# A change to a kernel

A Trainium2 kernel in Tile. Each change is traced through the code before it is run; then its result is given, and at the end why.

## The reference

~~~python
import numpy as np
import jax
import jax.numpy as jnp
def _softmax(x, axis=-1):
    return jax.nn.softmax(x, axis=axis)
def _gelu(x):
    return jax.nn.gelu(x, approximate=True)
def _silu(x):
    return jax.nn.silu(x)
def _sigmoid(x):
    return jax.nn.sigmoid(x)
def _layernorm(x, axis=-1, eps=1e-05):
    m = jnp.mean(x, axis=axis, keepdims=True)
    v = jnp.var(x, axis=axis, keepdims=True)
    return (x - m) / jnp.sqrt(v + eps)
def _scatter_add(tgt, idx, src, axis=0):
    return tgt.at[idx].add(src)
def _segment_sum(src, seg, n):
    return jax.ops.segment_sum(src, seg, n)
kernel_name = 'mk_gnn_resnorm_d1_gnn_r8_91c47e'
def setup_inputs(seed: int=0):
    np.random.seed(seed)
    _w = jnp.asarray
    def _rec_inputs():
        import jax
        import jax.numpy as jnp
        _gk = jax.random.key(seed)
        x = -0.000202 + 1 * jax.random.normal(jax.random.fold_in(_gk, 1), (6250, 128), jnp.float32)
        _s = jax.random.randint(jax.random.fold_in(_gk, 2), (50000,), 0, 6250, jnp.int32)
        _d = jax.random.randint(jax.random.fold_in(_gk, 3), (50000,), 0, 6250, jnp.int32)
        _loop = jnp.arange(6250, dtype=jnp.int32)
        src = jnp.concatenate([_s, _d, _loop])
        dst = jnp.concatenate([_d, _s, _loop])
        _o = jnp.argsort(dst, stable=True)
        src = src[_o]
        dst = dst[_o]
        edge_attr_64 = 4.13306e-05 + 1.00011 * jax.random.normal(jax.random.fold_in(_gk, 11), (106250, 64), jnp.float32)
        edge_weight = jax.random.uniform(jax.random.fold_in(_gk, 13), (106250,), jnp.float32, 0.0, 999.999)
        node_vec = jax.random.uniform(jax.random.fold_in(_gk, 14), (6250,), jnp.float32, 0.0, 999.994)
        return (x, src, dst, edge_attr_64, edge_weight, node_vec)
    x, src, dst, edge_attr_64, edge_weight, node_vec = _rec_inputs()
    def _L0_gnn_setup():
        import math
        import jax, jax.numpy as jnp
        import numpy as np
        N, E, D, MSG, TDIM, H = (6250, 125000, 128, 64, 32, 2)
        ED = MSG + TDIM
        def _transformer_conv(h, edge_attr, src, dst, Wq, bq, Wk, bk, Wv, bv, We, Ws, bs):
            n = h.shape[0]
            C = Wq.shape[1] // H
            q = (h @ Wq + bq).reshape(n, H, C)
            k = (h @ Wk + bk).reshape(n, H, C)
            v = (h @ Wv + bv).reshape(n, H, C)
            e = (edge_attr @ We).reshape(-1, H, C)
            kj = k[src] + e
            alpha = jnp.einsum('ehc,ehc->eh', q[dst], kj) / jnp.sqrt(jnp.asarray(C, h.dtype))
            amax = jax.lax.stop_gradient(jax.ops.segment_max(alpha, dst, num_segments=n))
            ex = jnp.exp(alpha - amax[dst])
            den = jax.ops.segment_sum(ex, dst, num_segments=n)
            a = ex / den[dst]
            out = jax.ops.segment_sum((v[src] + e) * a[:, :, None], dst, num_segments=n)
            return out.reshape(n, H * C) + h @ Ws + bs
        key = jax.random.key(seed)
        ks = jax.random.split(key, 32)
        f32 = jnp.float32
        nrm = lambda k, shp, s=1.0: jax.random.normal(k, shp, f32) * s
        x = nrm(ks[0], (N, D))
        last_update = jax.random.uniform(ks[1], (N,), f32, 0.0, 1000.0)
        edge_index = jax.random.randint(ks[2], (2, E), 0, N, dtype=jnp.int32)
        t = jax.random.uniform(ks[3], (E,), f32, 0.0, 1000.0)
        msg = nrm(ks[4], (E, MSG))
        s_in = 1.0 / math.sqrt(D)
        s_ed = 1.0 / math.sqrt(ED)
        def conv_params(kbase):
            kk = jax.random.split(kbase, 9)
            return dict(Wq=nrm(kk[0], (D, D), s_in), bq=jnp.zeros((D,), f32), Wk=nrm(kk[1], (D, D), s_in), bk=jnp.zeros((D,), f32), Wv=nrm(kk[2], (D, D), s_in), bv=jnp.zeros((D,), f32), We=nrm(kk[3], (ED, D), s_ed), Ws=nrm(kk[4], (D, D), s_in), bs=jnp.zeros((D,), f32))
        p1 = conv_params(ks[5])
        p2 = conv_params(ks[6])
        inp = {'x': x, 'last_update': last_update, 'edge_index': edge_index, 't': t, 'msg': msg, 'time_w': nrm(ks[7], (TDIM,)), 'time_b': nrm(ks[8], (TDIM,), 0.1), 'bn_g': jnp.ones((D,), f32), 'bn_b': jnp.zeros((D,), f32)}
        for name, p in (('1', p1), ('2', p2)):
            for k2, v2 in p.items():
                inp[k2 + name] = v2
        return inp
    _L0_gnn_all = _L0_gnn_setup()
    _L0_gnn_in = {k: v for k, v in _L0_gnn_all.items() if k in ('time_w', 'time_b', 'Wq1', 'bq1', 'Wk1', 'bk1', 'Wv1', 'bv1', 'We1', 'Ws1', 'bs1', 'Wq2', 'bq2', 'Wk2', 'bk2', 'Wv2', 'bv2', 'We2', 'Ws2', 'bs2', 'bn_g', 'bn_b')}
    del _L0_gnn_all
    return {'x': x, 'src': src, 'dst': dst, 'edge_attr_64': edge_attr_64, 'edge_weight': edge_weight, 'node_vec': node_vec, 'L0_gnn_time_w': _L0_gnn_in['time_w'], 'L0_gnn_time_b': _L0_gnn_in['time_b'], 'L0_gnn_Wq1': _L0_gnn_in['Wq1'], 'L0_gnn_bq1': _L0_gnn_in['bq1'], 'L0_gnn_Wk1': _L0_gnn_in['Wk1'], 'L0_gnn_bk1': _L0_gnn_in['bk1'], 'L0_gnn_Wv1': _L0_gnn_in['Wv1'], 'L0_gnn_bv1': _L0_gnn_in['bv1'], 'L0_gnn_We1': _L0_gnn_in['We1'], 'L0_gnn_Ws1': _L0_gnn_in['Ws1'], 'L0_gnn_bs1': _L0_gnn_in['bs1'], 'L0_gnn_Wq2': _L0_gnn_in['Wq2'], 'L0_gnn_bq2': _L0_gnn_in['bq2'], 'L0_gnn_Wk2': _L0_gnn_in['Wk2'], 'L0_gnn_bk2': _L0_gnn_in['bk2'], 'L0_gnn_Wv2': _L0_gnn_in['Wv2'], 'L0_gnn_bv2': _L0_gnn_in['bv2'], 'L0_gnn_We2': _L0_gnn_in['We2'], 'L0_gnn_Ws2': _L0_gnn_in['Ws2'], 'L0_gnn_bs2': _L0_gnn_in['bs2'], 'L0_gnn_bn_g': _L0_gnn_in['bn_g'], 'L0_gnn_bn_b': _L0_gnn_in['bn_b']}
def reference(x, src, dst, edge_attr_64, edge_weight, node_vec, L0_gnn_time_w, L0_gnn_time_b, L0_gnn_Wq1, L0_gnn_bq1, L0_gnn_Wk1, L0_gnn_bk1, L0_gnn_Wv1, L0_gnn_bv1, L0_gnn_We1, L0_gnn_Ws1, L0_gnn_bs1, L0_gnn_Wq2, L0_gnn_bq2, L0_gnn_Wk2, L0_gnn_bk2, L0_gnn_Wv2, L0_gnn_bv2, L0_gnn_We2, L0_gnn_Ws2, L0_gnn_bs2, L0_gnn_bn_g, L0_gnn_bn_b):
    import jax
    import jax.numpy as jnp
    def _L0_gnn_ref(x, last_update, edge_index, t, msg, time_w, time_b, Wq1, bq1, Wk1, bk1, Wv1, bv1, We1, Ws1, bs1, Wq2, bq2, Wk2, bk2, Wv2, bv2, We2, Ws2, bs2, bn_g, bn_b):
        import math
        import jax, jax.numpy as jnp
        import numpy as np
        N, E, D, MSG, TDIM, H = (6250, 125000, 128, 64, 32, 2)
        ED = MSG + TDIM
        def _transformer_conv(h, edge_attr, src, dst, Wq, bq, Wk, bk, Wv, bv, We, Ws, bs):
            n = h.shape[0]
            C = Wq.shape[1] // H
            q = (h @ Wq + bq).reshape(n, H, C)
            k = (h @ Wk + bk).reshape(n, H, C)
            v = (h @ Wv + bv).reshape(n, H, C)
            e = (edge_attr @ We).reshape(-1, H, C)
            kj = k[src] + e
            alpha = jnp.einsum('ehc,ehc->eh', q[dst], kj) / jnp.sqrt(jnp.asarray(C, h.dtype))
            amax = jax.lax.stop_gradient(jax.ops.segment_max(alpha, dst, num_segments=n))
            ex = jnp.exp(alpha - amax[dst])
            den = jax.ops.segment_sum(ex, dst, num_segments=n)
            a = ex / den[dst]
            out = jax.ops.segment_sum((v[src] + e) * a[:, :, None], dst, num_segments=n)
            return out.reshape(n, H * C) + h @ Ws + bs
        src, dst = (edge_index[0], edge_index[1])
        rel_t = last_update[src] - t
        rel_t_enc = jnp.cos(rel_t[:, None] * time_w[None, :] + time_b)
        edge_attr = jnp.concatenate([rel_t_enc, msg], axis=-1)
        h = _transformer_conv(x, edge_attr, src, dst, Wq1, bq1, Wk1, bk1, Wv1, bv1, We1, Ws1, bs1)
        mu = h.mean(axis=0)
        var = ((h - mu) ** 2).mean(axis=0)
        h = (h - mu) / jnp.sqrt(var + 1e-05) * bn_g + bn_b
        h = jax.nn.relu(h)
        return _transformer_conv(h, edge_attr, src, dst, Wq2, bq2, Wk2, bk2, Wv2, bv2, We2, Ws2, bs2)
    edge_index = jnp.stack([src, dst])
    x = _layernorm(x + _L0_gnn_ref(x, node_vec, edge_index, edge_weight, edge_attr_64, L0_gnn_time_w, L0_gnn_time_b, L0_gnn_Wq1, L0_gnn_bq1, L0_gnn_Wk1, L0_gnn_bk1, L0_gnn_Wv1, L0_gnn_bv1, L0_gnn_We1, L0_gnn_Ws1, L0_gnn_bs1, L0_gnn_Wq2, L0_gnn_bq2, L0_gnn_Wk2, L0_gnn_bk2, L0_gnn_Wv2, L0_gnn_bv2, L0_gnn_We2, L0_gnn_Ws2, L0_gnn_bs2, L0_gnn_bn_g, L0_gnn_bn_b), axis=-1)
    return x
~~~

## The kernel

This version passes the check below. Parts that the changes do not touch are left out, as marked.

~~~python
from contextlib import ExitStack
import concourse.bass as bass
import concourse.tile as tile
from concourse import mybir
from concourse._compat import with_exitstack
F32 = mybir.dt.float32
I32 = mybir.dt.int32
AF = mybir.ActivationFunctionType
OP = mybir.AluOpType
AX = mybir.AxisListType
P = 128
D = 128
H = 2
C = D // H
# ... lines 15 to 17 left out
GT = 4
GE = GT * P
# ... lines 20 to 34 left out
T = 8
CE = T * P
NN = P // H
NC = 105
EW = ED + 1
MID = P // 2 - 1
BITS = 8
EC = ED + 2 * BITS
# ... lines 43 to 50 stand in the diff
    nc = tc.nc
    N = x.shape[0]
    E = src.shape[0]
    NB = -(-N // P)
    NP = NB * P
    NF = N // P
    NR = N - NF * P
    EP = next(p for p in range(P, 0, -1) if E % p == 0)
    EC = E // EP
    G = E // GE + NB
    const = ctx.enter_context(tc.tile_pool(name="const", bufs=1))
    dram = ctx.enter_context(tc.tile_pool(name="dram", bufs=1, space=bass.MemoryType.DRAM))
# ... lines 63 to 71 left out
    nc.gpsimd.iota(jp, pattern=[[1, P]], base=0, channel_multiplier=-1)
    ident = const.tile([P, P], F32, name="ident")
    nc.vector.tensor_scalar(ident, jp, 0.0, None, op0=OP.is_equal)
    before = const.tile([P, P], F32, name="before")
    nc.vector.tensor_scalar(before, jp, 0.0, None, op0=OP.is_gt)
    ones = const.tile([P, P], F32, name="ones")
    nc.vector.memset(ones, 1.0)
    row = const.tile([P, 1], F32, name="row")
    nc.gpsimd.iota(row, pattern=[[0, 1]], base=0, channel_multiplier=1, allow_small_or_imprecise_dtypes=True)
# ... lines 81 to 84 left out
        nc.sync.dma_start(t, bass.AP(tensor=ap.tensor, offset=ap.offset, ap=[[0, P], [1, n]]))
# ... lines 86 to 146 left out
    with tc.tile_pool(name="ow", bufs=2) as ow, tc.tile_pool(name="ops", bufs=1, space=bass.MemoryType.PSUM) as ops:
# ... lines 148 to 168 left out
        nc.gpsimd.iota(gi, pattern=[[1, G]], base=0, channel_multiplier=0, allow_small_or_imprecise_dtypes=True)
# ... lines 170 to 173 left out
        rows = const.tile([P, G], I32, name="rows")
        nc.vector.tensor_scalar(rows, blk, float(P), row, op0=OP.mult, op1=OP.add)
# ... lines 176 to 194 left out
    def project(c, b0, n, hT, kv_d, qt_d, work, psum):
        wq, bqs, wkvs, bkvs, _ = wt[c]
# ... lines 197 to 212 left out
    with tc.tile_pool(name="pw", bufs=2) as pw, tc.tile_pool(name="pps", bufs=2, space=bass.MemoryType.PSUM) as pps:
        for b0 in range(0, NB, 4):
            n = min(4, NB - b0)
            pt = pps.tile([P, GE], F32, name="pt")
# ... lines 217 to 223 left out
    with tc.tile_pool(name="rw", bufs=3) as rwp:
# ... lines 225 to 238 left out
    srcs = const.tile([P, G, GT], I32, name="srcs")
# ... lines 240 to 337 left out
                keep = work.tile([P, H], F32, name="keep")
# ... lines 339 to 345 left out
                    pp = p_pt.tile([P, GT, P], F32, name="pp")
                    for t in range(GT):
                        nc.tensor.transpose(pp[:, t, :], s[:, h, t * P:(t + 1) * P], ident)
                    pt = work.tile([P, GT, P], F32, name="pt")
# ... lines 350 to 374 left out
    with ExitStack() as bs:
        one = bs.enter_context(tc.tile_pool(name="bn1", bufs=1))
        pw = bs.enter_context(tc.tile_pool(name="bnw", bufs=2))
        pps = bs.enter_context(tc.tile_pool(name="bnp", bufs=2, space=bass.MemoryType.PSUM))
        hT = one.tile([P, NP], F32, name="hT")
        for b0 in range(0, NB, 4):
# ... lines 381 to 384 left out
            pt = pps.tile([P, GE], F32, name="pt")
# ... lines 386 to 391 left out
        nc.vector.tensor_scalar(hT, hT, mu, None, op0=OP.subtract)
# ... lines 393 to 398 left out
        scale = one.tile([P, 1], F32, name="scale")
        nc.vector.reciprocal(scale, std)
        nc.vector.tensor_mul(scale, scale, bng)
        for b0 in range(0, NB, 4):
# ... lines 403 to 407 left out
    with tc.tile_pool(name="ln", bufs=2) as ln:
        nb = 7
        for b0 in range(0, NB, nb):
# ... lines 411 to 428 left out
            full = min(n, NF - b0)
# ... lines 430 to 435 left out
def load_features(nc, pl, mw, x, node_vec):
    N = x.shape[0]
    NF = N // P
    NR = N - NF * P
    xall = pl.xall = pl.hT[:, :NF * D].rearrange("p (b d) -> p b d", d=D)
    pl.cuts = list(zip(range(0, NF, 12), [*range(12, NF, 12), NF]))
    for b0, b1 in pl.cuts:
# ... lines 443 to 450 left out
def pass_features(nc, pl, mw, dram, N):
    NF = pl.xall.shape[1]
    pl.xv_d = dram.tile([N, 1 + D], F32, name="xv_d")
    rows = mw.tile([P, NF, 1 + D], F32, name="fxrows", bufs=1)
    nc.vector.tensor_copy(rows[:, :, 0], pl.times)
    to = pl.xv_d[:NF * P, :].rearrange("(p b) d -> p b d", b=NF)
    for i, (b0, b1) in enumerate(pl.cuts):
# ... lines 458 to 462 left out
def room(nc, pl, const, c, w, brief=None):
# ... lines 464 to 468 left out
    pl.raw[c] = (wq, wk, web, bq, bk)
    pl.web[c] = web
    pl.ws[c] = ws
# ... lines 472 to 480 left out
    nc.sync.dma_start(t, bass.AP(tensor=ap.tensor, offset=ap.offset, ap=[[0, P], [1, n]]))
    return t
def load_others(nc, pl, const, conv2, bn_g, bn_b):
    for i, (to, ap) in enumerate(pl.later):
# ... lines 485 to 487 left out
    pl.bs2 = broadcast(nc, const, "fbs2", conv2["bs"], D)
    yield
    pl.bng = load_column(nc.sync, const, "fbng", bn_g)
    pl.bnb = load_column(nc.sync, const, "fbnb", bn_b)
    yield
def matrices(nc, pl, c, const, bank, brief=None):
    wq, wk, web, bq, bk = pl.raw[c]
    turned = []
    for i, w in enumerate((wq, wk, web)):
        pt = bank()
# ... lines 498 to 508 left out
    for i, kt in enumerate((wkt, wett)):
        for h in range(H):
# ... lines 511 to 515 left out
            pb = bank()
# ... lines 517 to 523 left out
def codes(nc, pl, const, mw, bank):
# ... lines 525 to 530 left out
    pt = bank()
    nc.tensor.transpose(pt, cn, pl.ident)
    pl.code = const.tile([P, P], F32, name="fcode")
    nc.vector.tensor_copy(pl.code, pt)
def tables(nc, pl, c, fT, b0, work, bank):
    o = work.tile([P, GE, H, 3 - c], F32, name="fo", tag="fo", bufs=1)
    for i, (a, b) in enumerate(pl.mats[c]):
        pg = bank()
        nc.tensor.matmul(pg, a, fT, start=True, stop=True)
        if i == 2 * H:
            nc.scalar.activation(o[:, :, :, 2], pg[:, :, None].to_broadcast([P, GE, H]), AF.Identity, bias=b)
        elif i < H:
            nc.scalar.activation(o[:, :, i, 0], pg, AF.Identity, bias=b)
        else:
            nc.vector.scalar_tensor_tensor(
                o[:, :, i - H, 1].rearrange("p (b n) -> p b n", n=P), pg.rearrange("p (b n) -> p b n", n=P), b,
# ... lines 547 to 552 stand in the diff
    NF = xall.shape[1]
    nc.vector.memset(xT[:, N:], 0.0)
    lanes = xT[:, :NF * P].rearrange("d (p b) -> d b p", b=NF)
    for b0 in range(0, NF, 4):
        n = min(4, NF - b0)
        px = mp.tile([P, 4, P], F32, name="fpx")
        for i in range(n):
            nc.tensor.transpose(px[:, i], xall[:, b0 + i], pl.ident)
# ... lines 561 to 567 left out
def ordered(ctx: ExitStack, tc: tile.TileContext, pl, x, dst, edge_attr_64, conv2, bn_g, bn_b, out):
    nc = tc.nc
    N = x.shape[0]
    E = dst.shape[0]
    NP = pl.NP
    hT = pl.hT
    ident, wv, web, tw, tb = pl.ident, pl.wv, pl.web, pl.tw, pl.tb
    const = ctx.enter_context(tc.tile_pool(name="fconst", bufs=1))
    dram = ctx.enter_context(tc.tile_pool(name="fdram", bufs=1, space=bass.MemoryType.DRAM))
    h_d = dram.tile([N, D], F32, name="h_d")
    hn_d = dram.tile([N, D], F32, name="hn_d")
    at_round = [0]
    stats = const.tile([P, -(-N // GE), 6], F32, name="fstats")
    res_d = dram.tile([NP, D], F32, name="res_d")
# ... lines 582 to 587 stand in the diff
    merged = const.tile([P, 2, 3 * NN, H], F32, name="fmerged")
# ... lines 589 to 598 stand in the diff
        work = cs.enter_context(tc.tile_pool(name=f"fwork{c}", bufs=2))
        small = cs.enter_context(tc.tile_pool(name=f"fsmall{c}", bufs=3))
        lnp = cs.enter_context(tc.tile_pool(name="fln", bufs=2)) if c else None
        p_tr = cs.enter_context(tc.tile_pool(name=f"fp_tr{c}", bufs=3, space=bass.MemoryType.PSUM))
        p_s = cs.enter_context(tc.tile_pool(name=f"fp_s{c}", bufs=3, space=bass.MemoryType.PSUM))
        p_a = cs.enter_context(tc.tile_pool(name=f"fp_a{c}", bufs=1, space=bass.MemoryType.PSUM))
        p_o = cs.enter_context(tc.tile_pool(name=f"fp_o{c}", bufs=1, space=bass.MemoryType.PSUM))
        pl.bank = lambda: p_tr.tile([P, GE], F32, name="fpg", tag="tr")
        together = mybir.DependencyInfo(mybir.DependencyClass.Sync, mybir.DependencyReason.DATA)
        ets = [pl.xT[:EC, i * CE:(i + 1) * CE] for i in range(AHEAD + 2)]
        ch = {}
        norm = [None] * 5
        lot = []
# ... lines 612 to 617 stand in the diff
                tc.add_manual_dep(dma.ins, after.ins.name, together, reason="transfers of a round are issued together")
        def hold(to, ap):
            if holding[0]:
                held.append((to, ap))
            else:
                send(to, ap)
        def transfers(k, after=None):
            for to, ap in held:
                send(to, ap, after)
                after = None
            held.clear()
            if not on(k):
                return
            s = plan(k)
            lo, hi = first(k)
            if k % LOT == 0:
                n = min(LOT, NC - k)
                lot[:] = [nc.sync.alloc_register(name=f"at{c}_{k}_{i}") for i in range(2 * n)]
                nc.sync.load(lot, pl.starts[0:1, 2 * k:2 * (k + n)])
            s.nb = nc.sync.snap(lot[2 * (k % LOT)], min_val=lo, max_val=hi)
            s.edge = load.tile([P, T * (MSG + TD)], F32, name="fedge", bufs=4)
            s.msg = s.edge[:, :T * MSG].rearrange("p (t d) -> p t d", d=MSG)
            s.z = s.edge[:, T * MSG:].rearrange("p (t d) -> p t d", d=TD)
            if c:
                send(s.edge, edge_d[k], after)
# ... lines 643 to 655 stand in the diff
            return ch[k]
# ... lines 657 to 670 stand in the diff
        def on(j):
            return 0 <= j < NC
        def gather(step):
            k, t = queue.pop(0)
            row = nc.gpsimd.indirect_dma_start(
                out=ch[k].f[:, t, (1 if c else 0):1 + D], out_offset=None,
                in_=(h_d if k < RAW else hn_d) if c else pl.xv_d,
                in_offset=bass.IndirectOffsetOnAxis(ap=pl.srcs[:, t, k:k + 1], axis=0))
            if step is not None:
                tc.add_manual_dep(row.ins, step.ins.name, together, reason="gathers keep to the pace of the chunks")
            ch[k].rows.append(row)
        def mark(k):
            nc.vector.memset(ch[k].f[:, :, D + EW:1 + D + EW], 1.0)
        def fetch_whole(k):
# ... lines 685 to 690 stand in the diff
        shape = [P, T, TD]
        turned = []
        def encode(k):
            s = ch[k]
            assert len(s.rows) == T
            arg = work.tile(shape, F32, name="farg")
            rel = work.tile([P, T], F32, name="frel")
# ... lines 698 to 708 left out
        def settle(k):
            s = ch[k]
            nc.vector.tensor_copy(s.f[:, :, 1 + D + TD:D + EW], s.msg)
        def place():
            for k in turned:
                encoded(k)
                hold(edge_d[k], ch[k].edge)
            turned.clear()
        def turn_in(k, u):
            s = ch[k]
            if u == 0:
# ... lines 720 to 726 stand in the diff
                turn = nc.tensor.transpose(px[:, t * P:(t + 1) * P], s.f[:, u * 4 + t, 1:1 + D], ident)
                for row in s.rows if k < NC - 1 else ():
                    tc.add_manual_dep(turn.ins, row.ins.name, together, reason="all rows of a chunk are awaited at once")
                s.rows = []
            tick(turn, u == 1)
            if c and k < RAW:
                nc.scalar.activation(s.ft[:, u * GE:(u + 1) * GE], px, AF.Relu, bias=pl.shift, scale=pl.scale)
            else:
                copy(s.ft[:, u * GE:(u + 1) * GE], px)
            if c:
                return
            pe = p_tr.tile([P, GE], F32, name="fpe", tag="tr")
            for t in range(4):
                turn = nc.tensor.transpose(pe[:EC, t * P:(t + 1) * P], s.f[:, u * 4 + t, 1 + D:], ident)
            tick(turn, True)
            copy(s.et[:, u * GE:(u + 1) * GE], pe[:EC])
            if u:
                hold(et_d[k], s.et)
        def score(k, u):
            s = ch[k]
            if u == 0:
                s.ps = []
            ps = p_s.tile([P, GE], F32, name="fps")
            s.ps.append(ps)
            w = slice(u * GE, (u + 1) * GE)
            tick(nc.tensor.matmul(ps, s.tab[:, :, 0], s.ft[:, w], start=True, stop=False))
            tick(nc.tensor.matmul(ps, s.tab[:EC, :, 1], s.et[:, w], start=False, stop=True), True)
        def lowest(k):
            s = ch[k]
            low = small.tile([P, 2], F32, name="flow")
            for u in range(2):
                nc.vector.tensor_reduce(low[:, u:u + 1], s.ps[u], AX.X, OP.min)
            s.bias = small.tile([P, 1], F32, name="fm")
            nc.vector.tensor_scalar(s.bias, low[:, 0:1], HIGHEST, low[:, 1:2], op0=OP.min, op1=OP.min)
# ... lines 761 to 765 left out
        def turn_weights(k):
            s = ch[k]
            s.pt = work.tile([P, CE], F32, name="fpt")
            for u in range(2):
                pp = p_tr.tile([P, GE], F32, name="fppt", tag="tr")
# ... lines 771 to 774 left out
                last = nc.scalar.copy(s.pt[:, u * GE:(u + 1) * GE], pp)
# ... lines 776 to 793 left out
        def normalise(k):
            rows = ch[k].f[:, :, 1:1 + D]
# ... lines 796 to 815 left out
        def apply(k):
# ... lines 817 to 828 left out
            for h in range(H):
                r = slice(h * C, (h + 1) * C)
                nc.tensor.matmul(po[:NN, 0, r], at[:, 0, :, h], wv[c][:, r], start=True, stop=False)
                last = nc.tensor.matmul(po[:NN, 0, r], at[:, 1, :, h], web[c][:, r], start=False, stop=True)
# ... lines 833 to 872 left out
        def store(j, at, rows, scale):
            o = small.tile([NN, D], F32, name="fout", bufs=5)
            nc.scalar.activation(o, rows, AF.Copy, scale=scale)
            hold(out[bass.ds(at, NN), :] if j < NC - 1 else out[N - NN:N, :], o)
        def pull(gen, n):
            for _ in range(n):
                next(gen, None)
        def encoded(k):
            nc.vector.tensor_copy(ch[k].f[:, :, 1 + D:1 + D + TD], ch[k].z)
# ... lines 882 to 887 stand in the diff
            turn_weights(b)
            place()
            score(y, 1)
            lowest(y)
            finish_turn(a)
            turn_in(z, 0)
            weigh(y)
            turn_in(z, 1)
# ... lines 896 to 908 left out
            apply(b)
            finish(b)
            gather_sums(z, lambda: finish_turn(y))
            apply(y)
# ... lines 913 to 926 stand in the diff
            score(y, 0)
            turn_weights(b)
            score(y, 1)
            lowest(y)
            finish_turn(a)
            turn_in(z, 0)
# ... lines 933 to 958 left out
            apply(z)
            close()
            stores()
            finish(z)
# ... lines 963 to 969 stand in the diff
                if c == 0:
                    if on(k + AHEAD):
                        fetch(k + AHEAD)
                    if k == -3:
# ... lines 974 to 1001 stand in the diff
                    turn_in(k + 1, 1)
                if on(k - 2):
                    apply(k - 2)
                if on(k + 2):
                    settle(k + 2)
                if c == 0 and on(k + 2):
                    encode(k + 2)
                if on(k - 1):
# ... lines 1010 to 1016 stand in the diff
                    regs = [nc.vector.alloc_register(name=f"end{i}") for i in range(2)]
                    nc.vector.load(regs, pl.nbs[0:1, ENDS:NC])
                    ends[:] = [nc.vector.snap(r, min_val=first(ENDS + i)[0], max_val=first(ENDS + i)[1])
                               for i, r in enumerate(regs)]
                if c and on(k):
                    if k < RAW:
                        normalise(k)
                    encoded(k)
                if c and on(k + ahead):
# ... lines 1026 to 1032 left out
    NT = NP // GE
    with tc.tile_pool(name="fpw", bufs=2) as pw:
        with tc.tile_pool(name="ftp", bufs=3, space=bass.MemoryType.PSUM) as mp, tc.manual_schedule():
            turn_features(nc, pl, mp, N)
        def pass_rows(b0):
            r0 = b0 * GE
            n = min(GE, N - r0)
            rows = turned_rows(b0)
            nc.vector.bn_stats(stats[:, b0], hT[:, r0:r0 + n])
# ... lines 1042 to 1077 stand in the diff
                yield from pass_rows(b0)
        with tc.manual_schedule():
            conv(0, rest())
            moments = const.tile([P, 2], F32, name="fmom")
            nc.vector.bn_aggr(moments, stats)
# ... lines 1083 to 1085 left out
            scale = pl.scale = const.tile([P, 1], F32, name="fscale")
            nc.vector.reciprocal(scale, std)
            nc.vector.tensor_mul(scale, scale, pl.bng)
            shift = pl.shift = const.tile([P, 1], F32, name="fshift")
            nc.vector.tensor_mul(shift, scale, moments[:, 0:1])
            nc.vector.tensor_sub(shift, pl.bnb, shift)
            def residual(b0):
                r0 = b0 * GE
                xr = pw.tile([P, 4, D], F32, name="fxr", tag="rows", bufs=3)
                n = min(GE, N - r0)
                full = n // P
                if full:
                    nc.scalar.dma_start(xr[:, :full], x[r0:r0 + full * P, :].rearrange("(b p) d -> p b d", p=P))
                if full < 4:
                    nc.vector.memset(xr[:, full:], 0.0)
                    nc.scalar.dma_start(xr[:n - full * P, full], x[r0 + full * P:N, :])
                yield
                pg = pl.bank().rearrange("p (b d) -> p b d", d=D)
                for i in range(4):
                    nc.tensor.matmul(pg[:, i], hT[:, r0 + i * P:r0 + (i + 1) * P], pl.ws[1], start=True, stop=True)
                nc.vector.tensor_add(xr, xr, pg)
                nc.vector.tensor_add(xr, xr, pl.bs2[:, None, :].to_broadcast([P, 4, D]))
                nc.scalar.dma_start(res_d[r0:r0 + GE, :].rearrange("(b p) d -> p b d", p=P), xr)
            def block(b0):
                res = residual(b0)
                next(res)
                yield from tables(nc, pl, 1, hT[:, b0 * GE:(b0 + 1) * GE], b0, pw, lambda: pl.bank())
                next(res, None)
                yield
# ... lines 1115 to 1143 stand in the diff
    nc = tc.nc
    N = x.shape[0]
    E = src.shape[0]
    step = -(-E // NC)
    keep = ctx.enter_context(tc.tile_pool(name="keep", bufs=1))
    made = ctx.enter_context(tc.tile_pool(name="made", bufs=1, space=bass.MemoryType.DRAM))
    nbs = keep.tile([1, NC], I32, name="nbs")
    starts = keep.tile([1, 2 * NC], I32, name="starts")
    oki = keep.tile([1, 1], I32, name="oki")
    got = Plan()
    with tc.tile_pool(name="plan", bufs=1) as pl, tc.tile_pool(name="planw", bufs=2) as mw, \
            tc.tile_pool(name="planp", bufs=2, space=bass.MemoryType.PSUM) as pp, tc.manual_schedule():
        R = NC - 1
        win = pl.tile([R, P], I32, name="win")
        for r0, r1 in ((0, R // 16 * 16), (R // 16 * 16, R)):
            nc.sync.dma_start(win[r0:r1], bass.AP(tensor=dst.tensor, offset=dst.offset + step * (r0 + 1) - MID,
                                                  ap=[[step, r1 - r0], [1, P]]))
        NP = got.NP = -(-(N + NN) // GE) * GE
        got.hT = keep.tile([P, NP], F32, name="fhT")
        nc.gpsimd.memset(got.hT[:, N:], 0.0)
        got.rest = keep.tile([P, 1 + D], F32, name="fxrest")
        got.raw, got.web, got.ws, got.mats = {}, {}, {}, ([], [])
        got.tab_d = [made.tile([P, NP, H, 3 - c], F32, name=f"tab{c}_d") for c in (0, 1)]
        x0 = pl.tile([P, GE // P, D], F32, name="fx0")
        for i, (to, ap) in enumerate(room(nc, got, keep, 0, conv1, pl)):
# ... lines 1169 to 1171 left out
        got.bs1 = load_column(nc.scalar, keep, "fbs1", conv1["bs"])
# ... lines 1173 to 1177 left out
        got.wv = [keep.tile([P, D], F32, name=f"fwv{c}") for c in (0, 1)]
        got.later = [*room(nc, got, keep, 1, conv2), (got.wv[1], conv2["Wv"])]
        jpp = pl.tile([P, P], I32, name="fjp")
        nc.gpsimd.iota(jpp, pattern=[[1, P]], base=0, channel_multiplier=-1)
        tau_i = pl.tile([P, 1], I32, name="tau_i")
        nc.gpsimd.iota(tau_i, pattern=[[0, 1]], base=step, channel_multiplier=step)
        lane_i = pl.tile([P, 1], I32, name="lane_i")
        nc.gpsimd.iota(lane_i, pattern=[[0, 1]], base=0, channel_multiplier=1)
        ident = got.ident = keep.tile([P, P], F32, name="fident")
        nc.vector.tensor_scalar(ident, jpp, 0.0, None, op0=OP.is_equal)
        nxt = pl.tile([P, NC], F32, name="nxt")
        nc.vector.tensor_scalar(nxt, jpp[:, :NC], 1.0, None, op0=OP.is_equal)
        ones = got.ones = keep.tile([P, P], F32, name="pones")
        nc.vector.memset(ones, 1.0)
        ends = pl.tile([1, 2, NC + 1], F32, name="ends")
        nc.vector.memset(ends[:, 0, NC:], float(N))
        nc.vector.memset(ends[:, 1, NC:], float(E))
        bitm = got.bitm = keep.tile([P, BITS], I32, name="fbitm")
        nc.gpsimd.memset(bitm[:, 0:1], 0)
# ... lines 1197 to 1202 stand in the diff
        cnt = pl.tile([R, 2], F32, name="cnt")
        for i, w in enumerate((slice(0, MID + 1), slice(MID, P))):
            nc.vector.tensor_scalar(eqw[:, w], winf[:, w], winf[:, MID:MID + 1], None, op0=OP.is_equal, op1=OP.add,
                                    accum_out=cnt[:, i:i + 1])
        edge = pl.tile([R, 2], F32, name="edge")
        nc.vector.tensor_scalar(edge[:, 0:1], cnt[:, 0:1], -1.0, 1.0, op0=OP.mult, op1=OP.add)
# ... lines 1209 to 1218 left out
        down_, up, node = (cut[:, i] for i in range(3))
# ... lines 1220 to 1234 left out
        NR = -(-NC // 16) * 16
# ... lines 1236 to 1243 left out
        for flat, dtype in ((src, I32), (dst, I32), (edge_weight, F32)):
            t = pl.tile([NR, T, P], dtype, name=f"rows{len(flats)}")
            nc.gpsimd.indirect_dma_start(
                out=t.rearrange("c t p -> c (t p)"), out_offset=None, in_=flat.rearrange("(e a) -> e a", a=1),
                in_offset=bass.IndirectOffsetOnAxis(ap=at[:NR], axis=0))
# ... lines 1249 to 1253 left out
        def bank():
            return pp.tile([P, P], F32, name="fpt")
        def wide():
            return pp.tile([P, GE], F32, name="fpx")
# ... lines 1258 to 1270 left out
        srcs = got.srcs = keep.tile([P, T, NC], I32, name="fsrcs")
        ew = got.ew = keep.tile([P, T, NC], F32, name="few")
        dsts = got.dsts = keep.tile([P, T, NC], I32, name="fdsts")
        def columns(t, to):
# ... lines 1275 to 1279 left out
            for t0 in range(0, T, 4):
                pt = pp.tile([P, 4, NC], F32, name="fpx")
# ... lines 1282 to 1284 left out
        for _ in matrices(nc, got, 0, keep, bank, pl):
            pass
        codes(nc, got, keep, mw, bank)
        pt = wide()
# ... lines 1289 to 1296 left out
        full = pl.tile([R, 2], F32, name="full")
# ... lines 1298 to 1308 left out
        for _ in first_table:
            pass
        columns(flats[0], srcs)
        for _ in passed:
            pass
        got.tw = broadcast(nc, keep, "ftw", time_w, TD)
        got.tb = broadcast(nc, keep, "ftb", time_b, TD)
        nc.sync.dma_start(got.wv[0], conv1["Wv"])
        pb = pp.tile([1, 1], F32, name="pb", tag="one", bufs=1)
# ... lines 1318 to 1324 left out
    got.nbs, got.starts = nbs, starts
# ... lines 1326 to 1352 left out
~~~

## The check

Each version is built for the chip and then run in the instruction-level simulator with its race detector on. The run must end, and the outputs must be finite and agree with the reference within bounds. A version can fail by a data race, a semaphore race, a deadlock, NaN or inf, wrong values, a read of memory that it has not written, or a refusal by the build. The simulator fills memory that was never written with NaN and refuses most reads of bytes that still belong to an earlier tile. Tile gives a tile its slot at its first write; tiles of one tag take their slots in the order in which the code first writes them, while other ready work may be reordered; a deadlock over slots is found when the kernel is built.

## Change 1, to the kernel above

~~~diff
--- before.py
+++ after.py
@@ -43,8 +43,12 @@
 FW = 1 + D + EC
 APART = 2.0 ** 120
 HIGHEST = 2.0 ** 119
-LG = 10
-STARTS = (*range(0, 91, LG), 96, 100, 103, 104)
+LG = 8
+STARTS = (*range(0, 97, LG), 100, 103, 104)
+LATE = 5
+EARLY = 2
+AHEAD = 4
+RAW = 6
 @with_exitstack
 def general(ctx: ExitStack, tc: tile.TileContext, x, src, dst, edge_attr_64, edge_weight, node_vec,
             time_w, time_b, conv1, conv2, bn_g, bn_b, out):
@@ -547,6 +551,7 @@
                 pl.code[:, None, :].to_broadcast([P, GE // P, P]), op0=OP.add, op1=OP.add)
         if i == len(pl.mats[c]) - 1:
             nc.scalar.dma_start(pl.tab_d[c][:, b0 * GE:(b0 + 1) * GE], o)
+            pl.table = o
         yield
 def turn_features(nc, pl, mp, N):
     xT, xall = pl.xT, pl.xall
@@ -582,6 +587,13 @@
     edge_d = dram.tile([NC, P, T * (MSG + TD)], F32, name="edge_d")
     et_d = dram.tile([NC, EC, CE], F32, name="et_d")
     xT = pl.xT = const.tile([P, NP], F32, name="fxT")
+    feat = ctx.enter_context(tc.tile_pool(name="ffeat", bufs=AHEAD + 2))
+    begun = {}
+    late, nlate = pl.late, pl.nlate
+    last = late // GE
+    split = late % GE // P
+    assert 0 < split and last == -(-N // GE) - 2
+    which = [xT[:, k * nlate * CE:(k + 1) * nlate * CE].rearrange("n (b e) -> n b e", e=CE) for k in range(EARLY)]
     def first(k):
         return max(0, N - NN * (NC - k)), min(N - 1 if k == NC - 1 else N - NN, NN * k)
     base = N - 2 * NN
@@ -589,10 +601,8 @@
     ENDS = NC - 2
     qpi = const.tile([P, 1], F32, name="qpi")
     nc.vector.memset(qpi, HALF_PI)
-    AHEAD = 4
-    RAW = 3
     LOT = 8
-    def conv(c, extra, first_blocks=None):
+    def conv(c, extra, start=None):
         ahead = AHEAD - c
         cs = ExitStack()
         load = cs.enter_context(tc.tile_pool(name=f"fload{c}", bufs=AHEAD + 2))
@@ -612,6 +622,7 @@
         cols = []
         ends = []
         done = []
+        upto = [RAW]
         def send(to, ap, after=None):
             dma = nc.sync.dma_start(to, ap)
             if after is not None:
@@ -643,13 +654,22 @@
             else:
                 sl = nc.sync.snap(lot[2 * (k % LOT) + 1], min_val=0, max_val=E - CE)
                 send(s.msg, edge_attr_64[bass.ds(sl, CE), :].rearrange("(p t) d -> p t d", t=T), after)
-            s.tab = load.tile([P, NN * H, 3 - c], F32, name="ftab")
-            nc.sync.dma_start(s.tab, pl.tab_d[c][:, bass.ds(s.nb, NN)].rearrange("p n h w -> p (n h) w"))
             if c:
                 s.et = ets[k % len(ets)]
+            if c and k < ahead:
                 nc.sync.dma_start(s.et, et_d[k])
-                s.r = load.tile([NN, D], F32, name="fr", bufs=AHEAD + 3)
-                nc.sync.dma_start(s.r, res_d[bass.ds(s.nb, NN), :] if k < NC - 1 else res_d[N - NN:N, :])
+                return
+            load_table(s)
+            if c:
+                nc.sync.dma_start(s.et, et_d[k])
+                load_root(k)
+        def load_table(s):
+            s.tab = load.tile([P, NN * H, 3 - c], F32, name="ftab", bufs=AHEAD + 2 - c)
+            nc.sync.dma_start(s.tab, pl.tab_d[c][:, bass.ds(s.nb, NN)].rearrange("p n h w -> p (n h) w"))
+        def load_root(k):
+            s = ch[k]
+            s.r = load.tile([NN, D], F32, name="fr", bufs=AHEAD + 2)
+            nc.sync.dma_start(s.r, res_d[bass.ds(s.nb, NN), :] if k < NC - 1 else res_d[N - NN:N, :])
         def plan(k):
             if k not in ch:
                 ch[k] = Plan()
@@ -657,14 +677,14 @@
         def fetch(k):
             s = plan(k)
             s.rows = []
-            s.f = f = load.tile([P, T, FW], F32, name="ff", bufs=ahead + 2 - c)
+            s.f = f = feat.tile([P, T, FW], F32, name="ff")
             if c == 0:
                 bits = small.tile([P, T, BITS], I32, name="fbits")
                 nc.vector.tensor_tensor(bits, pl.dsts[:, :, k:k + 1].to_broadcast([P, T, BITS]),
                                         pl.bitm[:, None, :].to_broadcast([P, T, BITS]), OP.bitwise_and)
                 nc.vector.tensor_scalar(f[:, :, D + EW:D + EW + BITS], bits, 0.0, None, op0=OP.is_equal)
                 nc.vector.tensor_copy(f[:, :, D + EW + BITS:], bits)
-        queue = [(k, t) for k in range(NC) for t in range(T)]
+        queue = [(k, t) for k in range(EARLY * c, NC) for t in range(T)]
         allowed = [-1, False]
         held = []
         holding = [False]
@@ -685,6 +705,24 @@
             fetch(k)
             for _ in range(T):
                 gather(None)
+        def begin():
+            for k in range(EARLY):
+                f = begun[k] = feat.tile([P, T, FW], F32, name="ff")
+                for t in range(T):
+                    nc.gpsimd.indirect_dma_start(
+                        out=f[:, t, 1:1 + D], out_offset=None, in_=h_d,
+                        in_offset=bass.IndirectOffsetOnAxis(ap=pl.srcs[:, t, k:k + 1], axis=0))
+        def complete(k):
+            f = ch[k].f
+            for u in range(2):
+                pg = pl.bank().rearrange("p (t d) -> p t d", d=D)
+                for i in range(4):
+                    t = u * 4 + i
+                    for b in range(nlate):
+                        nc.tensor.matmul(pg[:, i], which[k][:, b, t * P:(t + 1) * P], pl.last[b], start=b == 0,
+                                         stop=b == nlate - 1)
+                rows = f[:, u * 4:u * 4 + 4, 1:1 + D]
+                nc.vector.tensor_add(rows, rows, pg)
         def tick(step, extra=False):
             if queue and queue[0][0] <= allowed[0] and (allowed[1] or not extra):
                 gather(step)
@@ -720,7 +758,7 @@
                 s.ft = work.tile([P, CE], F32, name="fft")
                 if c == 0:
                     s.et = work.tile([EC, CE], F32, name="fet")
-            assert u or len(s.rows) == T
+            assert u or len(s.rows) == T or c and k < EARLY
             copy = nc.vector.tensor_copy if u and k == NC - 1 else nc.scalar.copy
             px = p_tr.tile([P, GE], F32, name="fpx", tag="tr")
             for t in range(4):
@@ -882,6 +920,10 @@
         def stores():
             while done:
                 store(*done.pop(0))
+        def store_some():
+            for _ in extra:
+                assert False
+            put_rows(h_d, last, turned_rows(last, 0, split), 0, split)
         def first_ends():
             a, b, y, z = range(NC - 4, NC)
             score(y, 0)
@@ -913,14 +955,14 @@
             divide(z)
             finish(y)
             finish_turn(z)
-            last = -(-N // GE) - 1
-            rows = [turned_rows(last - 1)]
+            rows = [turned_rows(last, split)]
             apply(z)
             finish(z)
-            rows.append(turned_rows(last))
-            for i, r in enumerate(rows):
-                put_rows(h_d, last - 1 + i, r, i)
-            for b0 in (last - 1, last):
+            rows.append(turned_rows(last + 1))
+            pl.last = [rows[i // 4][:, i % 4] for i in range(split, split + nlate)]
+            put_rows(h_d, last, rows[0], split)
+            put_rows(h_d, last + 1, rows[1], other=True)
+            for b0 in (last, last + 1):
                 nc.vector.bn_stats(stats[:, b0], hT[:, b0 * GE:min(N, (b0 + 1) * GE)])
         def second_ends():
             a, b, y, z = range(NC - 4, NC)
@@ -963,7 +1005,27 @@
             close()
             stores()
         with cs, tc.manual_schedule():
-            for k in range(-ahead, ENDS):
+            if c:
+                for k in range(ahead):
+                    transfers(k)
+                for k in range(EARLY):
+                    s = plan(k)
+                    s.f, s.rows = begun[k], []
+                for k in range(EARLY, RAW):
+                    fetch_whole(k)
+                complete(0)
+                start(0)
+                ch[0].tab = pl.table[:, :NN].rearrange("p n h w -> p (n h) w")
+                settle(0)
+                for k in range(ahead):
+                    mark(k)
+                turn_in(0, 0)
+                turn_in(0, 1)
+                start(1)
+                settle(1)
+                for k in range(1, ahead):
+                    load_table(ch[k])
+            for k in range(0 if c else -ahead, ENDS):
                 holding[0] = 0 <= k < ENDS - 1
                 if k < 0:
                     transfers(k + ahead)
@@ -974,28 +1036,31 @@
                         for _ in range(2 * T):
                             gather(None)
                     allowed[:] = k + 3, k < 4
-                elif k < 0:
-                    fetch_whole(k + ahead)
-                    if k == -ahead:
-                        first_blocks()
                 if on(k):
                     score(k, 0)
                 after = turn_weights(k - 1) if on(k - 1) else None
                 place()
+                if c == 0 and k == ENDS - 1:
+                    assert not queue
+                    store_some()
+                    begin()
                 if k >= 0:
                     transfers(k + ahead, after)
                 if on(k):
                     score(k, 1)
                 if on(k):
                     lowest(k)
+                if c and 0 < k + 1 < EARLY:
+                    complete(k + 1)
                 if on(k - 2):
                     finish_turn(k - 2)
                 if on(k + 1):
                     turn_in(k + 1, 0)
                 if on(k - 1):
                     gather_sums(k - 1)
-                if c and k >= 0 and on(k + ahead):
-                    fetch_whole(k + ahead)
+                while c and k >= ahead and upto[0] < min(NC, k + AHEAD + 2):
+                    fetch_whole(upto[0])
+                    upto[0] += 1
                 if on(k):
                     weigh(k)
                 if on(k + 1):
@@ -1010,7 +1075,12 @@
                     divide(k - 1)
                 if k >= 0:
                     at_round[0] = k
-                    pull(extra, 2 if k < 4 or k > 96 else 1)
+                    pull(extra, 2 if k < 4 or k > (96 if c else 80) else 1)
+                if c and k < 3:
+                    start(2 + k)
+                    if k == 0:
+                        for j in range(ahead):
+                            load_root(j)
                 if on(k - 2):
                     finish(k - 2)
                 if c and k == NC - LOT:
@@ -1042,36 +1112,60 @@
             yield
             put_rows(h_d, b0, rows)
             yield
-        def turned_rows(b0):
+        def turned_rows(b0, i0=0, i1=GE // P):
             r0 = b0 * GE
-            n = -(-min(GE, N - r0) // P)
+            i1 = min(i1, -(-min(GE, N - r0) // P))
             pt = pl.bank().rearrange("p (b d) -> p b d", d=P)
-            for i in range(n):
+            for i in range(i0, i1):
                 nc.tensor.transpose(pt[:, i], hT[:, r0 + i * P:r0 + (i + 1) * P], ident)
             rows = pw.tile([P, GE // P, P], F32, name="fhr", tag="rows", bufs=3)
-            nc.vector.tensor_copy(rows[:, :n], pt[:, :n])
+            nc.vector.tensor_copy(rows[:, i0:i1], pt[:, i0:i1])
             return rows
-        def put_rows(to, b0, rows, other=False):
+        def put_rows(to, b0, rows, i0=0, i1=GE // P, other=False):
             r0 = b0 * GE
             n = min(GE, N - r0)
             full = n // P
-            if full:
-                nc.sync.dma_start(to[r0:r0 + full * P, :].rearrange("(b p) d -> p b d", p=P), rows[:, :full])
-            left = n - full * P
+            whole = min(full, i1)
+            if whole > i0:
+                nc.sync.dma_start(to[r0 + i0 * P:r0 + whole * P, :].rearrange("(b p) d -> p b d", p=P), rows[:, i0:whole])
+            left = n - full * P if full < i1 else 0
             for a, b in ((0, left // 16 * 16), (left // 16 * 16, left)):
                 if a < b:
                     (nc.scalar if other and a else nc.sync).dma_start(to[r0 + full * P + a:r0 + full * P + b, :], rows[a:b, full])
+        def clear_late():
+            rows = pw.tile([P, GE // P, P], F32, name="fhr", tag="rows", bufs=3)
+            nc.vector.memset(rows, 0.0)
+            put_rows(h_d, last, rows, split)
+            put_rows(h_d, last + 1, rows)
+        def find_late():
+            for k in range(EARLY):
+                node = pw.tile([P, T], F32, name="fnode", bufs=1)
+                nc.vector.tensor_copy(node, pl.srcs[:, :, k])
+                for u in range(2):
+                    diag = pw.tile([P, GE // P, P], F32, name="fhr", tag="rows", bufs=3)
+                    for i in range(GE // P):
+                        j = u * (GE // P) + i
+                        nc.vector.tensor_scalar(diag[:, i], ident, node[:, j:j + 1], None, op0=OP.mult)
+                    yield
+                    pg = pl.bank()
+                    nc.tensor.matmul(pg, pl.ones, diag.rearrange("p b n -> p (b n)"), start=True, stop=True)
+                    for b in range(nlate):
+                        nc.vector.tensor_scalar(which[k][:, b, u * GE:(u + 1) * GE], pg, pl.ids[:, b:b + 1], None,
+                                                op0=OP.is_equal)
+                    yield
         def rest():
             def second():
                 yield from load_others(nc, pl, const, conv2, bn_g, bn_b)
                 yield from matrices(nc, pl, 1, const, lambda: pl.bank()[:, :P])
             others = second()
+            clear_late()
             for b0 in range(1, NT):
                 yield from tables(nc, pl, 0, xT[:, b0 * GE:(b0 + 1) * GE], b0, pw, lambda: pl.bank())
                 for _ in range(2):
                     next(others, None)
                     yield
             yield from others
+            yield from find_late()
             for b0 in range(-(-N // GE) - 2):
                 while at_round[0] < 3 + max(k for k in range(NC) if first(k)[0] < (b0 + 1) * GE):
                     yield
@@ -1115,29 +1209,37 @@
             def relu(b0):
                 r = slice(b0 * GE, (b0 + 1) * GE)
                 nc.scalar.activation(hT[:, r], hT[:, r], AF.Relu, bias=shift, scale=scale)
-            def first_blocks():
-                for b0 in range(1, NT):
-                    relu(b0)
-                for b0 in range(-(-N // GE)):
-                    put_rows(hn_d, b0, turned_rows(b0))
-            with tc.tile_pool(name="fpp2", bufs=3, space=bass.MemoryType.PSUM) as pp, tc.manual_schedule():
-                pl.bank = lambda: pp.tile([P, GE], F32, name="fpg")
-                relu(0)
-                for _ in block(0):
-                    pass
-                diag = const.tile([P, 2, P], F32, name="fdiag")
-                spread = pl.spread = const.tile([P, 2, P], F32, name="fspread")
-                pb = pp.tile([P, 2, P], F32, name="fpb", bufs=1)
-                for i, col in enumerate((scale, shift)):
-                    nc.vector.tensor_scalar(diag[:, i], ident, col, None, op0=OP.mult)
-                    nc.tensor.matmul(pb[:, i], pl.ones, diag[:, i], start=True, stop=True)
-                nc.vector.tensor_copy(spread, pb)
+            def start(i):
+                if i == 0:
+                    relu(0)
+                    for _ in tables(nc, pl, 1, hT[:, :GE], 0, pw, lambda: pl.bank()):
+                        pass
+                elif i == 1:
+                    diag = pw.tile([P, 2, P], F32, name="fdiag", tag="rows", bufs=3)
+                    spread = pl.spread = const.tile([P, 2, P], F32, name="fspread")
+                    pb = pl.bank().rearrange("p (i n) -> p i n", n=P)
+                    for j, col in enumerate((scale, shift)):
+                        nc.vector.tensor_scalar(diag[:, j], ident, col, None, op0=OP.mult)
+                        nc.tensor.matmul(pb[:, j], pl.ones, diag[:, j], start=True, stop=True)
+                    nc.vector.tensor_copy(spread, pb[:, :2])
+                    for b0 in cuts[0][1:]:
+                        relu(b0)
+                else:
+                    if i == 2:
+                        for _ in residual(0):
+                            pass
+                    for b0 in cuts[i - 2]:
+                        put_rows(hn_d, b0, turned_rows(b0))
+                    for b0 in cuts[i - 1] if i < 4 else ():
+                        relu(b0)
             def rest():
                 for b0 in range(1, NT):
                     yield from block(b0)
                     yield
                     yield
-            conv(1, rest(), first_blocks)
+            nb_ = -(-N // GE)
+            cuts = [range(i * nb_ // 3, (i + 1) * nb_ // 3) for i in range(3)]
+            conv(1, rest(), start)
 @with_exitstack
 def tile_gnn_resnorm(ctx: ExitStack, tc: tile.TileContext, x, src, dst, edge_attr_64, edge_weight, node_vec,
                      time_w, time_b, conv1, conv2, bn_g, bn_b, out):
@@ -1197,6 +1299,11 @@
         for i in range(1, BITS):
             nc.gpsimd.memset(bitm[:, i:i + 1], 1 << (i - 1))
         got.lanes = lane_i
+        got.late = (N - NN * LATE) // P * P
+        got.nlate = -(-(N - got.late) // P)
+        got.ids = keep.tile([P, got.nlate], F32, name="fids")
+        nc.gpsimd.iota(got.ids, pattern=[[P, got.nlate]], base=got.late, channel_multiplier=1,
+                       allow_small_or_imprecise_dtypes=True)
         winf = pl.tile([R, P], F32, name="winf")
         nc.vector.tensor_copy(winf, win)
         eqw = pl.tile([R, P], F32, name="eqw")
~~~

### Trace

1. The diff, hunk by hunk.
 - Constants: LG 8, STARTS, LATE 5, EARLY 2, AHEAD 4, RAW 6.
 - `tables` keeps `pl.table = o` (tag "fo", bufs=1).
 - `ordered`: pool `ffeat` (6 slots), and `which` views on `xT`.
 - `conv` takes `start`; `upto` is added.
 - `transfers` returns early for c=1, k<ahead; `load_table` ("ftab", 6-c slots) and `load_root` ("fr", 6 slots) are split off.
 - `fetch` takes "ff" from `feat`; `queue` starts at EARLY*c; `begin` and `complete` are new; the assert in `turn_in` is relaxed.
 - `store_some` is new; the end of `first_ends` stores only the late blocks.
 - The main loop: a prologue for c=1, a start at 0, and `complete`, `start` and `load_root` inside rounds.
 - `turned_rows`/`put_rows` take block ranges; `clear_late` and `find_late` are new.
 - `first_blocks` and the block-0 code become `start(i)`; `cuts` is new.
 - Setup: `got.late`, `got.nlate`, `got.ids`.

2. Numbers. N=6250, NN=64, NC=105, GE=512, so NP=ceil(6314/512)*512=6656 and NT=13. late=(6250-320)//128*128=5888 and nlate=ceil(362/128)=3. last=11 and split=256//128=2. The assert wants 11 == 13-2 and 0<2, which holds. `which` spans 2*3*1024=6144 columns of 6656, so it is in bounds. `ids` is [128,3], written by the iota on GpSimd in SBUF.

3. Are the h_d rows that `begin` gathers all written? `clear_late` zeroes rows 5888 to 6249 (block 11 from i0=2, then block 12). `pass_rows` covers blocks 0 to 10, and `store_some` writes rows 5632 to 5887 with `put_rows(h_d, last, ..., 0, split)`. Chunk 100 and later start at node 6250-320=5930 or above, so rows below 5888 are final at round 102. The zeros stand for the late nodes, and `complete` adds them. The rows are present.

4. Does `for _ in extra: assert False` fire? Pulls before round 102 are 8 (k 0..3), 77 (k 4..80) and 42 (k 81..101), which is 127. Needs: 12 blocks of about 7 yields are 84, `find_late` has 8, and 11 `pass_rows` with two printed yields are 22, so 114. The wait for b0=10 ends at round 98 (k at most 95, plus 3), leaving pulls enough. The yield count of `second` stands partly on unprinted lines, but up to 24 of its steps are taken inside the loop. No firing shows.

5. Slots of `feat`. Conv 0 takes 105 tiles, and `begin` takes numbers 105 and 106 in the slots of chunks 99 and 100. At round 102 `gather_sums` of chunk 100 (round 101) is already written; `apply(100)` follows `begin`, and its lines are partly left out, so whether it reads `f` cannot be read there. Conv 1 adds chunks 2 to 5 in its prologue, so 6 tiles are live. The next come at k>=3 via `upto`, limit k+6: at k=3 chunks 6 to 8 need the slots of 0 to 2, and `gather_sums(2)` precedes the while loop in round 3. No cycle shows.

6. Tag "rows" (3 slots) for `pl.last`. The two tiles come from `first_ends`, `diag` in `start(1)` takes the third slot, and `xr` in `start(2)` takes the slot of the first tile. The last reader of `pl.last` is `complete(1)`, at k=0 ahead of `start(2)`. That order is right. `ch[0].tab` views the "fo" tile; `score(0, ...)` reads it in round 0 before `pull` reaches block 1, so it closes.

7. What does `complete(0)` read from `which[0]`? `find_late` writes xT columns 0:3072 for k=0 and 3072:6144 for k=1. In conv 1, `ets = [pl.xT[:EC, i * CE:(i + 1) * CE] ...]` lies on the same tile: ets[0..2] are columns 0:3072. The prologue runs `for k in range(ahead): transfers(k)` first, and for k<3 that issues `nc.sync.dma_start(s.et, et_d[k])` into ets[0..2]. `complete(0)` comes after. Tile keeps the write before the read, so the matmul sees edge features on partitions 0..111 in place of the 0/1 match matrix. Likewise, in round 0 `transfers(3)` fills ets[3], the first third of `which[1]`, before `complete(1)`. The rows of chunks 0 and 1 become finite but wrong. This fault is certain.

8. What does `load_root` read? `res_d` is written only by `residual`. Before the change `block(0)` ran whole before conv 1 started. Now `residual(0)` runs in `start(2)`, which round 0 reaches through `if c and k < 3: start(2 + k)`, after `pull`. For chunks 0..2 `load_root(j)` follows that call, so they are served. Chunk 3 is not.
 - Round 0 of conv 1, ahead=3: `if k >= 0: transfers(k + ahead, after)` is `transfers(3)`.
 - 3 is not below ahead, so it runs `load_table(s)`, the et transfer and `load_root(k)`.
 - `load_root(3)` issues `nc.sync.dma_start(s.r, res_d[bass.ds(s.nb, NN), :])`, with nb at most 192, so rows within 0:256.
 - `start(2)` and even the first `pull` of `rest()`, which begins block 1, come later in the same round.
 So no write to any byte of `res_d` precedes this read. Conv 0 never touches it, and dependency tracking can only order the later write after the read. The tile has not had its first write, thus not even a slot.

9. Is that read reached by a sibling? Chunk 4 is loaded in round 1, after `residual(0)`, with nb at most 256, so rows within 0:320 and served. Chunk 3 alone reads early. `tab_d[1]` for chunk 3 needs columns below 256, written by `tables` in `start(0)` before, so that one holds. `hn_d` is first gathered at k=3, chunk 6, after `start(2)` to `start(4)` wrote all 13 blocks, so it holds too.

10. Weighing. Two faults are certain on every schedule. Step 7 gives finite wrong values, seen only in a comparison at the end. Step 8 is a read of DRAM that nothing has written, in a tile with no first write, and it is met during the build or run before any comparison; were it let through, its NaN would reach the output rows of chunk 3. The forecast is a read of unwritten memory, with NaN as the next most likely report.

Verdict before the run: it reads memory that it has not written, or goes out of bounds (chance of passing: 3 in 100).

### Result

The version produced NaN or inf.

~~~text
NonfiniteError: res_d_396 has 8192 nan elements, 100%
~~~

## Trying a fix

Step 8 found it: the 8192 NaN elements, 100% of the read from `res_d`, are the 64 x 128 rows that `load_root(3)` fetches before `residual(0)`. Loading root 3 after `start(2)` supplies the order. Step 7's clobbering of `which` by `ets` would surface next, so `complete` moves ahead of those transfers.

~~~diff
--- before.py
+++ after.py
@@ -658,10 +658,10 @@
                 s.et = ets[k % len(ets)]
             if c and k < ahead:
-                nc.sync.dma_start(s.et, et_d[k])
                 return
             load_table(s)
             if c:
                 nc.sync.dma_start(s.et, et_d[k])
-                load_root(k)
+                if k > ahead:
+                    load_root(k)
         def load_table(s):
             s.tab = load.tile([P, NN * H, 3 - c], F32, name="ftab", bufs=AHEAD + 2 - c)
@@ -1015,4 +1015,6 @@
                     fetch_whole(k)
                 complete(0)
+                for k in range(ahead):
+                    nc.sync.dma_start(ch[k].et, et_d[k])
                 start(0)
                 ch[0].tab = pl.table[:, :NN].rearrange("p n h w -> p (n h) w")
@@ -1045,4 +1047,6 @@
                     store_some()
                     begin()
+                if c and 0 < k + 1 < EARLY:
+                    complete(k + 1)
                 if k >= 0:
                     transfers(k + ahead, after)
@@ -1051,6 +1055,4 @@
                 if on(k):
                     lowest(k)
-                if c and 0 < k + 1 < EARLY:
-                    complete(k + 1)
                 if on(k - 2):
                     finish_turn(k - 2)
@@ -1080,5 +1082,5 @@
                     start(2 + k)
                     if k == 0:
-                        for j in range(ahead):
+                        for j in range(ahead + 1):
                             load_root(j)
                 if on(k - 2):
~~~

Roots 0 to 3 now follow `residual(0)`, which writes rows 0 to 511, and six "fr" slots cover chunks r-2 to r+3. `complete(0)` precedes the writes of `ets[0..2]`, and `complete(1)` precedes that of `ets[3]`; `score(0, 0)` still finds its features. The remaining risk is a fault later in conv 1, past the point where the first run stopped, or one in left-out lines. A pass is more likely than not. Chance of passing: 70 in 100.

The patched version passed the check.

The passing run confirms the whole patch in the simulator, not on a chip. It cures the fault by placing root 3's read of `res_d` behind the write in `residual(0)`. That six "fr" slots cover the chunks rests on where `s.r` is last read, which stands in left-out lines. Step 7's hunks were not run alone, so they are not proven singly. "`complete` moves ahead" is true of `complete(1)` alone; for `complete(0)`, the `et_d` loads move behind it. Given up are the early `et_d` loads, root 3's load ahead of `start(2)`, and the late place of `complete(1)`.

## Why change 1 failed

The rule comes from the check: memory never written is filled with NaN. Tile can only place a later write behind an earlier read; it cannot supply the missing one.

In the kernel before the change, `first_blocks` and the block-0 code stood apart, and `for _ in block(0): pass` ran whole before `conv(1, ...)`. That protected the load.

The result on a chip would be unsound as well: by the code order, chunk 3 would load whatever those DRAM bytes held.

The trace in hindsight. Step 8 decided it. Step 10 ranked an unwritten-memory report first and NaN second; the report came as NaN from that same read.

Step 6 leaves out a tile where it says "`xr` in `start(2)` takes the slot of the first tile". `pull(extra, ...)` runs before `start(2)`, so block 1's `xr` is the tag's next tile and that of `start(2)` the one after; both still follow `complete(1)`.

Step 8's "not even a slot" is a guess, and the message shows that the read ran.

Step 7's overlay of `ets` on `which` stands in the code, but no run reported its clobbering. The overlay stays in the patched version, where `complete` reads `which` before `ets` is written on those columns. Steps 4 and 5 leaned on left-out lines.

To carry over. When a change moves the producer of a buffer from before a loop into its rounds, go through the reads of that buffer, beginning with the first round's prefetch, which here looks `ahead` chunks forward, and check that a write of the bytes read stands earlier in the code.
